# A change to a kernel

A Trainium2 kernel in raw Bass. Each change is traced through the code before it is run; then its result is given, and at the end why.

## The inputs

From the reference program:

~~~python
kernel_name = 'mk_xattn_ffn_d1_seqx_r2_94b504'
~~~

The reference program's inputs, by name, type and shape:

~~~text
x: float32 [32, 256, 512]
ctx_1024: float32 [32, 256, 512]
mask_BxS2_bf1: bool [32, 256]
mask_BxSxS2_bk0: bool [32, 256, 256]
L0_xattn_Wq: float32 [512, 512]
L0_xattn_Wk: float32 [512, 512]
L0_xattn_Wv: float32 [512, 512]
L0_xattn_Wo: float32 [512, 512]
L0_ffn_tile_sigs: float32 [8, 32]
L0_ffn_W: float32 [8, 512, 512]
L0_ffn_b: float32 [8, 512]
~~~

## The kernel

This version passes the check below. Parts that the changes do not touch are left out, as marked.

~~~python
from contextlib import ExitStack
import numpy as np
import concourse.bass as bass
from concourse import mybir
F32 = mybir.dt.float32
F32R = mybir.dt.float32r
I32 = mybir.dt.int32
U32 = mybir.dt.uint32
U8 = mybir.dt.uint8
U16 = mybir.dt.uint16
BF16 = mybir.dt.bfloat16
ALU = mybir.AluOpType
ACT = mybir.ActivationFunctionType
AX = mybir.AxisListType
P = 128
B, S, DM = 32, 256, 512
H, DH = 16, 32
KC = DM // P
HG = P // DH
BK = 64
# ... lines 21 to 26 left out
NE, DP = 8, 32
PB = P // B
NR = (S + NE * (PB - 1)) // PB
# ... lines 30 to 35 left out
def wait_alone(eng, sem, value, passed):
    wait(eng, sem, value)
    if not isinstance(value, int):
        eng.sem_inc(passed, 1)
def wait(eng, sem, value):
    if isinstance(value, int) and value <= 0:
        return
    eng.wait_ge(sem, value)
# ... lines 44 to 66 left out
        self.groups = B // nb
# ... lines 68 to 85 left out
        self.groups = B // self.nb
        self.tiles = self.groups * self.c
def kernel_program(nc, x, x_t, ctx_t, mask, pad, wq, wk, wv, wo, sigs_t, wf, bf, ident_d, choose_d, slots_d, place_d, pe_t, out):
    x1 = nc.dram_tensor("x1_scratch", (B * S, DM + 2), F32, kind="Internal").ap()
    top = ExitStack()
    with top:
        def sb(name, shape, dt=F32, stack=top):
            return stack.enter_context(nc.sbuf_tensor(name, shape, dt))
        def sem(name):
            return top.enter_context(nc.semaphore(name))
        pS = top.enter_context(nc.psum_tensor("pS", [P, 2, 2 * 512], F32))
        pT = top.enter_context(nc.psum_tensor("pT", [P, 2, 512], F32))
        pA = top.enter_context(nc.psum_tensor("pA", [P, 2, 512], F32))
        ident = sb("ident", [P, P])
        neg_half = sb("neg_half", [P, 1])
        gather_rows = sb("gather_rows", [P, NR], I32)
        scatter_rows = sb("scatter_rows", [P, NR], I32)
        expert_of = sb("expert_of", [1, NR], I32)
# ... lines 104 to 109 left out
        bias_all = sb("bias_all", [P, NE, DM])
# ... lines 111 to 145 left out
        SHORT = h = Short()
# ... lines 147 to 182 left out
        cnt_i = sb("cnt_i", [P, 2, NE], I32, prep)
        cnt = sb("cnt", [P, NE], F32, prep)
        cnt_upto = sb("cnt_upto", [P, NE, NE], F32, prep)
        starts = sb("starts", [P, NE], F32, prep)
        match = sb("match", [P, 2, 2, PB * NR], BF16, prep)
        rows_f = sb("rows_f", [P, 2, NR], F32, prep)
        expert_f = sb("expert_f", [1, NR, NE - 1], F32, prep)
        started = sb("started", [1, NR], F32, prep)
# ... lines 191 to 198 left out
        h.y_mom = sb("y_mom", [P, 2, 2], F32, st)
        st.close()
        c_before, c_expert, c_first, c_upto, c_batch, c_pos = columns(choose, CHOOSE)
# ... lines 202 to 214 stand in the diff
            sp.dma_start(part_of(t, 1).bitcast(F32).rearrange("p (c n) -> p c n", c=KC),
                         wf[t].rearrange("(c p) n -> p c n", p=P)).then_inc(wf_loaded[t], 16)
# ... lines 217 to 225 stand in the diff
        ident_loaded = sem("ident_loaded")
        ones_set = sem("ones_set")
        half_set = sem("half_set")
# ... lines 229 to 236 left out
        bias_loaded = sem("bias_loaded")
# ... lines 238 to 246 left out
        x_loaded = [sem(f"x_loaded_{r}") for r in range(2 * SHORT.c)]
# ... lines 248 to 278 left out
        y_stored = [sem(f"y_stored_{b}") for b in range(2)]
# ... lines 280 to 318 left out
        def load_expert_set(sp, experts):
            for t in experts:
                load_expert(sp, t)
        def load_bias(sp):
            sp.dma_start(bias_all[:].rearrange("p t n -> p (t n)"),
                         bf.rearrange("(a t) n -> a (t n)", a=1).broadcast_to([P, NE * DM])).then_inc(bias_loaded, 16)
        def full_sync(sp, f):
            c = f.c
            def load_x(g, q):
# ... lines 328 to 331 left out
                sp.dma_start(f.x_sb[:, q, :], x[bass.ds(row, P), :]).then_inc(all_x_loaded[q], 16)
# ... lines 333 to 342 left out
            def load_mask(g):
                b0 = first_batch(g)
                wait_alone(sp, all_bias_ready, g * c, sync_passed)
                for n in range(f.nbk):
                    sp.dma_start(f.mask_u8[:, :, n, :],
                                 mask[f.first_block + n, :, bass.ds(b0, f.nb)].rearrange("p b q k -> p (b q) k"))\
                        .then_inc(all_mask_in, 16)
                sp.dma_start(f.pad_u8[:], pad[:, bass.ds(b0, f.nb)].rearrange("p b q -> p (b q)")).then_inc(all_mask_in, 16)
            def store_y(i, q):
                row = sp.snap(i * (c * P) + q * P) if not isinstance(i, int) else i * c * P + q * P
                sp.wait_ge(y_ready, i * c + q + 1)
                sp.dma_start(x1[bass.ds(row, P), :], f.y_sb[:, q % 2, :]).then_inc(y_stored[q % 2], 16)
# ... lines 355 to 363 left out
            with sp.Fori(1, f.groups) as i:
                group(i)
            sp.wait_ge(all_kt_done, f.groups * f.nt)
# ... lines 367 to 373 stand in the diff
            c = f.c
            def ctx_low(g):
                wait(pool, all_ctx_hi_ready, g + 1)
                pool.tensor_tensor(f.ctx_lo[:].rearrange("p c s k -> p s c k"), f.ctx_raw[:],
                                   f.ctx_hi[:].bitcast(F32).rearrange("p c s k -> p s c k"), ALU.subtract)\
                    .then_inc(all_ctx_lo_ready, 1)
            def rstd(g, q):
                n = g * c + q
                wait_alone(pool, all_mom_ready, n + 1, pool_passed)
                pool.tensor_scalar(f.rstd[:, q, 0:1], f.mom[:, q, 1:2], EPS, None, ALU.add).then_inc(all_var_ready, 1)
# ... lines 384 to 386 left out
                pool.tensor_scalar(f.rstd[:, q, 2:3], f.mom[:, q, 0:1], f.rstd[:, q, 1:2], -1.0,
                                   ALU.mult, ALU.mult).then_inc(all_shift_ready, 1)
            def y_rstd(i, q):
# ... lines 390 to 393 left out
                pool.tensor_scalar(f.y_mom[:, q % 2, 1:2], f.y_mom[:, q % 2, 1:2], EPS, None, ALU.add).then_inc(y_var_ready, 1)
                pool.wait_ge(y_var_ready, n + 1)
                pool.tensor_tensor(y[:, DM + 1:DM + 2], f.y_mom[:, q % 2, 1:2], neg_half[:], ALU.pow).then_inc(y_ready, 1)
            def mask_bias(g):
                wait_alone(pool, all_mask_in, 16 * (f.nbk + 1) * (g + 1), pool_passed)
                pool.tensor_scalar(f.pad_big[:], f.pad_u8[:], BIG, None, ALU.mult).then_inc(all_pad_ready, 1)
                wait(pool, all_s_drained, g * (c * f.nbk))
                wait_alone(pool, all_pad_ready, g + 1, pool_passed)
                for q in range(c):
                    pool.tensor_scalar(f.bias[:, q].rearrange("p n k -> p (n k)"),
                                       f.mask_u8[:, q].rearrange("p n k -> p (n k)"),
                                       f.pad_big[:, q:q + 1], -BIG, ALU.mult, ALU.add).then_inc(all_bias_ready, 1)
# ... lines 406 to 409 left out
                mask_bias(i)
                for q in range(c):
                    y_rstd(i, q)
# ... lines 413 to 419 stand in the diff
            def ctx_high(g):
                act.wait_ge(all_ctx_loaded, 16 * f.slots * (g + 1))
                wait(act, all_v_done, f.nt * g)
                act.copy(f.ctx_hi[:].rearrange("p c s k -> p s c k"), f.ctx_raw[:]).then_inc(all_ctx_hi_ready, 1)
            def xt_high(g, q):
                act.wait_ge(all_xt_done, g * c + q + 1)
                act.copy(f.xt_hi[:, :, q * P:(q + 1) * P], pT[:, q % 2, :].rearrange("p (c n) -> p c n", c=KC))\
                    .then_inc(all_xt_hi_ready, 1)
            def k_copy(g, t):
                act.wait_ge(all_k_done, g * f.nt + t + 1)
                act.copy(f.k_sb[:], pA[:, a_banks("K0")[0], :]).then_inc(all_a_drained[a_banks("K0")[0]], 1)
            def kt_copy(g, t):
                if isinstance(g, int) and g == 0:
# ... lines 433 to 435 left out
                for h in range(HG):
                    r = slice(h * DH, (h + 1) * DH)
                    src = pA[r, b, :].rearrange("p (c s k) -> p c s k", c=KC, s=2)
                    for s in range(2):
                        ins = act.copy(f.kd[r, 2 * t + s, :, (h % 2) * BK:(h % 2 + 1) * BK], src[:, :, s, :])
                ins.then_inc(all_a_drained[b], 1)
            def v_copy(g):
                for t in range(f.nt):
                    act.wait_ge(all_v_done, g * f.nt + t + 1)
                    src = pA[:, a_banks("V0")[0], :].rearrange("p (r e c) -> p r e c", r=H // 2, e=2)
                    for s in range(2):
                        for e in range(2):
                            ins = act.copy(f.vd[e * BK:(e + 1) * BK, 2 * t + s, :, e * DH:(e + 1) * DH],
                                           src[s * BK:(s + 1) * BK, :, e, :])
                    ins.then_inc(all_a_drained[a_banks("V0")[0]], 1)
            def q_copy(g, m):
                act.wait_ge(all_q_done, g * KC + m + 1)
                b = a_banks(f"Q{m}")[0]
                act.copy(f.qt[:, m, :], pA[:, b, 0:c * P]).then_inc(all_a_drained[b], 1)
# ... lines 455 to 464 left out
            def normalise(g, q):
                n = g * c + q
                wait(act, all_shift_ready, n + 1)
                wait(act, all_xt_done, n + 1 - c)
                act.activation(f.xn[:, q, :], f.x_sb[:, q, :], ACT.Identity, bias=f.rstd[:, q, 2:3],
                               scale=f.rstd[:, q, 1:2]).then_inc(all_xn_ready, 1)
            def ot_high(i, q):
                act.wait_ge(all_ot_done, i * c + q + 1)
                wait(act, op_done, i * c + q)
                act.copy(f.ot_hi[:].rearrange("p c n -> p (c n)"), pT[:, q % 2, :]).then_inc(ot_hi_ready, 1)
            def group(i):
                ctx_high(i)
                for q in range(c):
                    normalise(i, q)
# ... lines 479 to 487 left out
                    exps(i, q)
                    pt_copy(i, q)
                    ot_high(i, q)
# ... lines 491 to 497 stand in the diff
            dve.memset(f.kd[:], 0.0).then_inc(all_zeroed, 1)
            dve.memset(f.vd[:], 0.0).then_inc(all_zeroed, 1)
            def moments(g, q):
                n = g * c + q
# ... lines 502 to 506 left out
            def xt_low(g, q):
                dve.wait_ge(all_xt_hi_ready, g * c + q + 1)
                t = slice(q * P, (q + 1) * P)
                dve.tensor_tensor(f.xt_lo[:, :, t], pT[:, q % 2, :].rearrange("p (c n) -> p c n", c=KC),
                                  f.xt_hi[:, :, t].bitcast(F32), ALU.subtract).then_inc(all_t_drained[q % 2], 2)
            def mask_scores(i, q):
# ... lines 513 to 515 left out
                for k in range(f.nbk):
# ... lines 517 to 519 left out
                    dve.tensor_tensor(f.s_sb[:, k, :].rearrange("p (h k) -> p h k", h=H),
                                      pS[:, ring, :].rearrange("p (h k) -> p h k", h=H),
                                      f.bias[:, q, k:k + 1, :].broadcast_to([P, H, BK]), ALU.add).then_inc(all_s_drained, 1)
# ... lines 523 to 525 left out
            def shift_scores(i, q):
                dve.wait_ge(all_max_ready, i * c + q + 1)
                for k in range(f.nbk):
                    t = f.s_sb[:, k, :].rearrange("p (h k) -> p h k", h=H)
                    dve.scalar_tensor_tensor(t, f.row[:, q % 2, 0, :].unsqueeze(2).broadcast_to([P, H, BK]), FLOOR, t,
                                             ALU.max, ALU.subtract).then_inc(all_shifted, 1)
            def row_sums(i, q):
# ... lines 533 to 535 left out
                dve.tensor_reduce(f.row[:, q % 2, 1, :], t, AX.XY, ALU.add).then_inc(all_sum_ready, 1)
# ... lines 537 to 555 left out
            def residual(i, q):
                b, _ = f.output_read(i, q)
                dve.wait_ge(op_done, i * c + q + 1)
                wait(dve, y_stored[q % 2], 16 * (i * (c // 2) + q // 2))
                dve.tensor_tensor(f.y_sb[:, q % 2, 0:DM], pA[:, b, :], f.x_sb[:, q, :], ALU.add).then_inc(all_a_drained[b], 1)
# ... lines 561 to 578 left out
                    ot_low(i, q)
                    residual(i, q)
                    y_moments(i, q)
# ... lines 582 to 588 stand in the diff
                wait(pe, all_t_drained[b], f.t.before(i, name, b))
            def a_free(i, name):
                b = a_banks(name)[0]
# ... lines 592 to 596 left out
            def three(dst, lhs, rhs, k, last):
                for n, (a, b) in enumerate(((0, 0), (0, 1), (1, 0))):
                    mm = pe.matmul(dst, lhs[a], rhs[b], start=(k == 0 and n == 0), stop=(last and n == 2))
                return mm
            def transpose_x(i, q):
# ... lines 602 to 604 left out
                for k in range(KC):
                    mm = pe.transpose(pT[:, b, k * P:(k + 1) * P], f.xn[:, q, k * P:(k + 1) * P], ident[:])
# ... lines 607 to 710 left out
        def short_sync(sp, h):
# ... lines 712 to 728 left out
            def store_y(t):
                sp.wait_ge(y_ready, t + 1)
                sp.dma_start(x1[t * P:(t + 1) * P, :], h.y_sb[:, t % 2, :]).then_inc(y_stored[t % 2], 16)
# ... lines 732 to 749 left out
            def tiles():
# ... lines 751 to 756 left out
            def each_tile():
                for t in range(h.tiles):
                    g, q = divmod(t, h.c)
                    if q == 0 and g + 2 < h.groups:
                        load_ctx(g + 2)
                        load_xt(g + 2)
                    if q == 0 and g + 1 < h.groups:
                        load_mask(g + 1)
                    if 2 <= t and t + 6 < h.tiles:
                        load_x(t + 6)
                    if t >= 2:
                        store_y(t - 2)
                    if t == h.tiles - 5:
# ... lines 770 to 784 stand in the diff
        def short_gpsimd(pool, h):
            def ctx_low(g):
                pool.wait_ge(ctx_hi_ready, g + 1)
                pool.tensor_tensor(h.ctx_lo[:, g % 2].rearrange("p c s k -> p s c k"), h.ctx_raw[:],
                                   h.ctx_hi[:, g % 2].bitcast(F32).rearrange("p c s k -> p s c k"), ALU.subtract)\
                    .then_inc(ctx_lo_ready, 1)
            def xt_low(g):
                for k in range(KC):
                    pool.wait_ge(xt_hi_ready, KC * g + k + 1)
                    pool.tensor_tensor(h.xt_lo[:, k, :], h.xt_raw[:, k, :], h.xt_hi[:, k, :].bitcast(F32), ALU.subtract)\
                        .then_inc(xt_lo_ready, 1)
            def rstd(t):
# ... lines 797 to 799 left out
                pool.tensor_scalar(r[:, 0:1], h.mom[:, t % h.c, 1:2], EPS, None, ALU.add).then_inc(var_ready, 1)
# ... lines 801 to 803 left out
                pool.tensor_scalar(r[:, 2:3], r[:, 1:2], -SCALE, None, ALU.mult).then_inc(scale_ready, 1)
            def y_rstd(t):
# ... lines 806 to 808 left out
                pool.tensor_scalar(m[:, 1:2], m[:, 1:2], EPS, None, ALU.add).then_inc(y_var_ready, 1)
                pool.wait_ge(y_var_ready, t + 1)
                pool.tensor_tensor(y[:, DM + 1:DM + 2], m[:, 1:2], neg_half[:], ALU.pow).then_inc(y_ready, 1)
            def mask_bias(g):
                pool.wait_ge(mask_in, 32 * (g + 1))
                pool.tensor_scalar(h.pad_big[:], h.pad_u8[:], BIG, None, ALU.mult).then_inc(pad_ready, 1)
                wait(pool, s_drained, h.c * (g - 1))
                pool.wait_ge(pad_ready, g + 1)
                for q in range(h.c):
                    pool.tensor_scalar(h.bias[:, (h.c * g + q) % (2 * h.c), :], h.mask_u8[:, q, :],
                                       h.pad_big[:, q:q + 1], -BIG, ALU.mult, ALU.add).then_inc(bias_ready, 1)
# ... lines 820 to 837 left out
            def tiles():
                for t in range(h.tiles):
                    g, q = divmod(t, h.c)
                    if t >= 2:
                        y_rstd(t - 2)
                    if t + 2 < h.tiles:
                        rstd(t + 2)
                    if q == 1 and g + 1 < h.groups:
                        mask_bias(g + 1)
                    if t + 1 < h.tiles:
                        normalise_p(t + 1)
                    if q == 1 and g + 2 < h.groups:
# ... lines 850 to 858 stand in the diff
            def bank(b):
                return pS[:, 1, b * 512:(b + 1) * 512]
            def ctx_high(g):
                act.wait_ge(ctx_loaded, 16 * h.nb * (g + 1))
                wait(act, v_done, g - 1)
                act.copy(h.ctx_hi[:, g % 2].rearrange("p c s k -> p s c k"), h.ctx_raw[:]).then_inc(ctx_hi_ready, 1)
            def xt_high(g):
                act.wait_ge(xt_loaded, 16 * (g + 1))
                wait(act, q_done, KC * g)
                for k in range(KC):
                    act.copy(h.xt_hi[:, k, :], h.xt_raw[:, k, :]).then_inc(xt_hi_ready, 1)
            def k_copy(g):
                act.wait_ge(k_done, g + 1)
                act.copy(h.k_sb[:], bank(0)).then_inc(q_drained[0], 1)
            def kt_copy(g):
# ... lines 874 to 876 left out
                for j in range(HG):
                    r = slice(j * DH, (j + 1) * DH)
                    src = pS[r, 1, 512:1024].rearrange("p (c s k) -> p c s k", c=KC, s=2)
                    for s in range(2):
                        ins = act.copy(h.kd[r, g % 2, s, :, (j % 2) * BK:(j % 2 + 1) * BK], src[:, :, s, :])
                ins.then_inc(q_drained[1], 1)
            def v_copy(g):
                act.wait_ge(v_done, g + 1)
                src = bank(1).rearrange("p (r e c) -> p r e c", r=H // 2, e=2)
                for s in range(2):
                    for e in range(2):
                        ins = act.copy(h.vd[e * BK:(e + 1) * BK, g % 2, s, :, e * DH:(e + 1) * DH],
                                       src[s * BK:(s + 1) * BK, :, e, :])
                ins.then_inc(q_drained[1], 1)
            def q_copy(g, m):
                act.wait_ge(q_done, KC * g + m + 1)
                act.copy(h.qt[:, g % 2, m, :], bank(m % 2)).then_inc(q_drained[m % 2], 1)
# ... lines 894 to 898 left out
            def pt_copy(t):
                for b in range(2):
                    act.wait_ge(pt_done, 2 * t + b + 1)
                    act.copy(h.pt[:, 4 * b:4 * b + 4, :].rearrange("p r n -> p (r n)"), pT[:, b, :]).then_inc(p_copied, 1)
            def ot_high(t):
                act.wait_ge(pv_done, t + 1)
                wait(act, op_done, t)
                act.copy(h.ot_hi[:].rearrange("p c n -> p (c n)"), pA[:, 0, :]).then_inc(ot_hi_ready, 1)
            def w_high(n, raw, loaded, c):
                act.wait_ge(loaded, 16)
                act.copy(w_hi[n][:, c, :], raw[:, c * DM:(c + 1) * DM]).then_inc(w_hi_ready[n], 1)
# ... lines 910 to 912 left out
            act.dma_start(ident[:], ident_d).then_inc(ident_loaded, 16)
# ... lines 914 to 927 left out
            act.copy(w_hi["v"][:].rearrange("p c n -> p (c n)"), wv_raw[:]).then_inc(w_hi_ready["v"], 1)
# ... lines 929 to 931 left out
            act.copy(w_hi["o"][:].rearrange("p c n -> p (c n)"), wo_raw[:]).then_inc(w_hi_ready["o"], 1)
# ... lines 933 to 940 left out
            def tiles():
                for t in range(h.tiles):
                    g, q = divmod(t, h.c)
                    pt_copy(t)
                    if q == 1 and g + 2 < h.groups:
                        ctx_high(g + 2)
                    if q == 2 and g + 2 < h.groups:
                        xt_high(g + 2)
                    ot_high(t)
                    if t + 2 < h.tiles:
                        exps(t + 2)
                    if q == 0 and g + 1 < h.groups:
                        q_copy(g + 1, 1)
                        q_copy(g + 1, 2)
                    if q == 1 and g + 1 < h.groups:
                        q_copy(g + 1, 3)
                    if q == 2 and g + 1 < h.groups:
                        v_copy(g + 1)
                    if q == 2 and g + 2 < h.groups:
                        k_copy(g + 2)
# ... lines 961 to 969 stand in the diff
                r = t % (2 * h.c)
                dve.wait_ge(x_loaded[r], 16 * (t // (2 * h.c) + 1))
                dve.bn_stats(h.stat[:, t % 2, :], h.x_sb[:, r, :]).then_inc(stat_ready, 1)
# ... lines 973 to 975 left out
            def mask_scores(t):
# ... lines 977 to 979 left out
                dve.tensor_tensor(h.s_sb[:, t % h.c, :].rearrange("p (h k) -> p h k", h=H),
                                  pS[:, 0, :].rearrange("p (h k) -> p h k", h=H),
                                  h.bias[:, t % (2 * h.c):t % (2 * h.c) + 1, :].broadcast_to([P, H, BK]), ALU.add)\
# ... lines 983 to 988 left out
                dve.scalar_tensor_tensor(p, h.row[:, t % h.c, 0, :].unsqueeze(2).broadcast_to([P, H, BK]), FLOOR, p,
                                         ALU.max, ALU.subtract).then_inc(shifted, 1)
            def row_sums(t):
                row = h.row[:, t % h.c]
                dve.wait_ge(exp_ready, t + 1)
                dve.tensor_reduce(row[:, 1, :], h.s_sb[:, t % h.c, :].rearrange("p (h k) -> p h k", h=H),
                                  AX.X, ALU.add).then_inc(sum_ready, 1)
# ... lines 996 to 1004 left out
            def residual(t):
                dve.wait_ge(op_done, t + 1)
                wait(dve, y_stored[t % 2], 16 * (t // 2))
# ... lines 1008 to 1016 left out
            def done(ins):
                step[0] += 1
                ins.then_inc(rv, 1)
                dve.wait_ge(rv, step[0])
            def low(n, raw):
                dve.wait_ge(w_hi_ready[n], 1)
                dve.tensor_tensor(w_lo[n][:].rearrange("p c n -> p (c n)"), raw[:],
                                  w_hi[n][:].rearrange("p c n -> p (c n)").bitcast(F32), ALU.subtract)\
                    .then_inc(w_lo_ready[n], 1)
# ... lines 1026 to 1049 left out
            for c in range(KC):
                part = wq_raw[:, c * DM:(c + 1) * DM]
                dve.scalar_tensor_tensor(part, pT[:, 0, :], -1.0 / DM, part, ALU.mult, ALU.add).then_inc(wq_centred, 1)
# ... lines 1053 to 1081 left out
            dve.tensor_scalar(short_flag[:], pA[0:1, 1, 300:301], 0.0, None, ALU.is_equal).then_inc(flag_ready, 1)
            mask_scores(0)
            dve.wait_ge(rp, 3)
            done(dve.tensor_scalar(rows_f[:, 0, :], pT[:, 1, NR:2 * NR], c_batch, None, ALU.add))
            done(dve.tensor_scalar(rows_f[:, 1, :], pT[:, 1, 0:NR], -float(OOB), float(OOB), ALU.mult, ALU.add))
            done(dve.tensor_copy(gather_rows[:], rows_f[:, 0, :]))
            done(dve.tensor_tensor(scatter_rows[:], rows_f[:, 0, :], rows_f[:, 1, :], ALU.add))
# ... lines 1089 to 1091 left out
            def tiles():
                for t in range(h.tiles):
                    if t + 1 < h.tiles:
                        row_sums(t + 1)
                    if t + 2 < h.tiles:
                        mask_scores(t + 2)
                    if t > 0:
                        residual(t - 1)
                    ot_low(t)
                    if t > 0:
# ... lines 1102 to 1110 stand in the diff
                for n, (a, b) in enumerate(((0, 0), (0, 1), (1, 0))):
                    mm = pe.matmul(dst, lhs[a], rhs[b], start=(k == 0 and n == 0), stop=(k == KC - 1 and n == 2))
                return mm
# ... lines 1114 to 1116 left out
            def keys(part, g, k):
                return part[:, g % 2, k].rearrange("p s k -> p (s k)")
# ... lines 1119 to 1210 left out
            pe.matmul(pA[:, 1, 128:128 + NE], c_before, oh[1], start=False, stop=True).then_inc(rp, 1)
# ... lines 1212 to 1215 left out
            pe.matmul(pA[0:1, 1, 300:301], early[:], ones[:, 0:1], start=True, stop=True).then_inc(early_sum, 1)
# ... lines 1217 to 1227 left out
            def tiles():
                for t in range(h.tiles):
                    g, q = divmod(t, h.c)
                    transpose_p(t)
                    if t + 2 < h.tiles:
# ... lines 1233 to 1236 left out
                    if q == 0 and g + 1 < h.groups:
                        project_q(g + 1, 1)
                        project_q(g + 1, 2)
                    if q == 1 and g + 1 < h.groups:
                        project_q(g + 1, 3)
                    if q == 2 and g + 1 < h.groups:
                        project_v(g + 1)
                    if q == 2 and g + 2 < h.groups:
                        project_k(g + 2)
                    if q == 3 and g + 2 < h.groups:
                        transpose_k(g + 2)
# ... lines 1248 to 1253 stand in the diff
                    eng.wait_ge(x_loaded[r], 16)
                eng.wait_ge(ident_loaded, 16)
                eng.wait_ge(zeroed, 4)
                eng.wait_ge(bias_ready, SHORT.c)
                eng.wait_ge(mom_ready, 3)
                eng.wait_ge(scale_ready, 2)
                eng.wait_ge(ctx_lo_ready, 2)
                eng.wait_ge(xt_lo_ready, 2 * KC)
                eng.wait_ge(w_lo_ready["k"], KC)
                eng.wait_ge(w_lo_ready["q"], KC)
                eng.wait_ge(w_lo_ready["v"], 1)
                eng.wait_ge(w_lo_ready["o"], 1)
                eng.wait_ge(q_drained[0], 5)
                eng.wait_ge(q_drained[1], 5)
                eng.wait_ge(s_done, 2)
                eng.wait_ge(shifted, 2)
                eng.wait_ge(exp_ready, 2)
                eng.wait_ge(p_ready, 1)
                eng.wait_ge(rv, MATCHED + 7)
            def either(eng, short_part, full_part):
                eng.wait_ge(flag_ready, 1)
                short = eng.value_load(short_flag[0:1, 0:1], min_val=0, max_val=1)
                with eng.If(short == 1):
                    short_part()
                with eng.Else():
                    prologue_over(eng)
                    full_part(eng, FULL)
            @block.sync
            def _(sp):
                either(sp, short_sync(sp, SHORT), full_sync)
# ... lines 1284 to 1446 stand in the diff
    ang = (pos * div).astype(np.float32)
    pe = np.zeros((S, DP), np.float32)
    pe[:, 0::2] = np.sin(ang)
    pe[:, 1::2] = np.cos(ang)
    return np.ascontiguousarray(pe.T)
def route_tables():
    p = np.arange(P)
    before = (p[:, None] < p[None, :]).astype(np.float32)
    slot = np.concatenate([PB * np.arange(NR) + i for i in range(PB)])
    place = np.stack([(p // B == i) for i in range(PB)]).astype(np.float32)
    upto = (np.arange(NE)[None, :] < np.arange(NE)[:, None]).astype(np.float32)
    rows = lambda v: np.broadcast_to(np.asarray(v, np.float32)[None, :], (P, len(v)))
    choose = np.concatenate([before, rows(np.arange(NE) - NE), rows(np.arange(NE) - 2 * NE), rows(upto.reshape(-1)),
                             (S * (p % B))[:, None], np.stack([p, P + p], axis=1)], axis=1)
    slots = np.concatenate([rows(slot), rows(np.arange(NR))], axis=1)
# ... lines 1462 to 1500 left out
~~~

## The check

Each version is built for the chip and then run in the instruction-level simulator with its race detector on. The run must end, and the outputs must be finite and agree with the reference within bounds. A version can fail by a data race, a semaphore race, a deadlock, NaN or inf, wrong values, a read of memory that it has not written, or a refusal by the build. The simulator fills memory that was never written with NaN and refuses most reads of bytes that still belong to an earlier tile.

## Change 1, to the kernel above

~~~diff
--- before.py
+++ after.py
@@ -202,13 +202,12 @@
         c_slot, c_block = columns(slots, SLOTS)
         attn_stack.close()
         wf_hl = sb("wf_hl", [P, NE, 2 * KC * DM], F32R)
-        EARLY = (0, 1, 2, 4, 5)
-        POOL_LOW = EARLY[:4]
-        LATE = (6, 7, 3)
+        FIRST_FREE, LATER_FREE, LAST_FREE = (0, 1, 2, 4, 5), (6, 7), (3,)
         wf_loaded = [sem(f"wf_loaded_{t}") for t in range(NE)]
         wf_hi_ready = [sem(f"wf_hi_ready_{t}") for t in range(NE)]
         wf_lo_pool = sem("wf_lo_pool")
         wf_lo_dve = sem("wf_lo_dve")
+        wf_lo_ready = sem("wf_lo_ready")
         def part_of(t, n):
             return wf_hl[:, t, n * KC * DM:(n + 1) * KC * DM]
         def load_expert(sp, t):
@@ -217,9 +216,11 @@
         def expert_high(act, t):
             act.wait_ge(wf_loaded[t], 16)
             act.copy(part_of(t, 0), part_of(t, 1).bitcast(F32)).then_inc(wf_hi_ready[t], 1)
-        def expert_low(eng, t):
+        def expert_low(eng, t, first=0, last=KC - 1):
             eng.wait_ge(wf_hi_ready[t], 1)
-            return eng.tensor_tensor(part_of(t, 1), part_of(t, 1).bitcast(F32), part_of(t, 0).bitcast(F32), ALU.subtract)
+            part = slice(first * DM, (last + 1) * DM)
+            return eng.tensor_tensor(part_of(t, 1)[:, part], part_of(t, 1)[:, part].bitcast(F32),
+                                     part_of(t, 0)[:, part].bitcast(F32), ALU.subtract)
         mask_loaded = sem("mask_loaded")
         chosen_loaded = sem("chosen_loaded")
         slots_loaded = sem("slots_loaded")
@@ -367,7 +368,7 @@
             sp.wait_ge(all_q_done, f.groups * KC)
             sp.wait_ge(all_v_done, f.groups * f.nt)
             sp.wait_ge(op_done, f.groups * c)
-            load_expert_set(sp, (0, 1, 2, 4, 5, 6, 7, 3))
+            load_expert_set(sp, FIRST_FREE + LATER_FREE + LAST_FREE)
             for b in range(2):
                 sp.wait_ge(y_stored[b], 16 * f.groups * c // 2)
         def full_gpsimd(pool, f):
@@ -413,7 +414,7 @@
             group(0)
             with pool.Fori(1, f.groups) as i:
                 group(i)
-            for t in POOL_LOW:
+            for t in (0, 1):
                 expert_low(pool, t).then_inc(wf_lo_pool, 1)
         def full_scalar(act, f):
             c = f.c
@@ -491,7 +492,7 @@
             group(0)
             with act.Fori(1, f.groups) as i:
                 group(i)
-            for t in EARLY:
+            for t in FIRST_FREE + LATER_FREE + LAST_FREE:
                 expert_high(act, t)
         def full_vector(dve, f):
             c = f.c
@@ -582,7 +583,8 @@
             group(0)
             with dve.Fori(1, f.groups) as i:
                 group(i)
-            expert_low(dve, 5).then_inc(wf_lo_dve, 1)
+            for t in (2, 4, 5, 6, 7):
+                expert_low(dve, t).then_inc(wf_lo_dve, 1)
         def full_tensor(pe, f):
             c = f.c
             def t_free(i, name, b):
@@ -770,15 +772,15 @@
                         sp.wait_ge(kt_done, h.groups)
                         sp.wait_ge(q_done, KC * h.groups)
                         sp.wait_ge(v_done, h.groups)
-                        load_expert_set(sp, EARLY)
+                        load_expert_set(sp, FIRST_FREE)
                     if t == h.tiles - 2:
                         sp.wait_ge(s_done, h.tiles)
                         sp.wait_ge(s_drained, h.tiles)
-                        load_expert_set(sp, LATE[:2])
+                        load_expert_set(sp, LATER_FREE)
                 store_y(h.tiles - 2)
                 store_y(h.tiles - 1)
                 sp.wait_ge(op_done, h.tiles)
-                load_expert_set(sp, LATE[2:])
+                load_expert_set(sp, LAST_FREE)
                 for b in range(2):
                     sp.wait_ge(y_stored[b], 16 * h.tiles // 2)
             return tiles
@@ -850,9 +852,15 @@
                         ctx_low(g + 2)
                     if q == 2 and g + 2 < h.groups:
                         xt_low(g + 2)
-                    if g == h.groups - 1:
-                        expert_low(pool, POOL_LOW[q]).then_inc(wf_lo_pool, 1)
+                    if t == h.tiles - 2:
+                        for c in range(KC):
+                            ins = expert_low(pool, 0, c, c)
+                        ins.then_inc(wf_lo_pool, 1)
+                expert_low(pool, 1, 0, 0)
+                expert_low(pool, 1, 1, 1)
                 y_rstd(h.tiles - 2)
+                expert_low(pool, 1, 2, 2)
+                expert_low(pool, 1, 3, 3).then_inc(wf_lo_pool, 1)
                 y_rstd(h.tiles - 1)
             return tiles
         def short_scalar(act, h):
@@ -961,9 +969,13 @@
                     if q == 3 and g + 2 < h.groups:
                         kt_copy(g + 2)
                         q_copy(g + 2, 0)
-                    if g == h.groups - 1:
-                        expert_high(act, EARLY[q])
-                expert_high(act, EARLY[4])
+                    if t == h.tiles - 3:
+                        expert_high(act, 0)
+                    if t == h.tiles - 2:
+                        expert_high(act, 1)
+                        expert_high(act, 2)
+                for t in (4, 5, 6, 7, 3):
+                    expert_high(act, t)
             return tiles
         def short_vector(dve, h):
             def moments(t):
@@ -1102,9 +1114,11 @@
                         y_moments(t - 1)
                     if t + 3 < h.tiles:
                         moments(t + 3)
+                expert_low(dve, 2).then_inc(wf_lo_dve, 1)
                 residual(h.tiles - 1)
                 y_moments(h.tiles - 1)
-                expert_low(dve, EARLY[4]).then_inc(wf_lo_dve, 1)
+                for t in (4, 5, 6, 7):
+                    expert_low(dve, t).then_inc(wf_lo_dve, 1)
             return tiles
         def short_tensor(pe, h):
             def three(dst, lhs, rhs, k):
@@ -1248,6 +1262,139 @@
                         project_q(g + 2, 0)
                 project_o(h.tiles - 1)
             return tiles
+        R = 6
+        xg = sb("xg", [P, R, DM + 2])
+        xb = sb("xb", [P, 2, DM])
+        xn2 = sb("xn2", [P, 2, DM])
+        x2_hi = sb("x2_hi", [P, 2, DM], F32R)
+        x2_lo = sb("x2_lo", [P, 2, DM], F32R)
+        y2 = sb("y2", [P, 3, DM])
+        xb_ready = sem("xb_ready")
+        gathered = [sem(f"gathered_{r}") for r in range(R)]
+        xn2_ready = sem("xn2_ready")
+        x2t_done = sem("x2t_done")
+        x2_hi_ready = sem("x2_hi_ready")
+        x2_lo_ready = sem("x2_lo_ready")
+        f_done = sem("f_done")
+        y2_ready = sem("y2_ready")
+        scattered = [sem(f"scattered_{r}") for r in range(R)]
+        def experts_gpsimd(pool):
+            last_row = pool.to_reg(B * S - 1)
+            def gather(j):
+                r = j % R
+                wait(pool, y2_ready, j + 1 - R)
+                pool.indirect_dma_start(xg[:, r, :], None, x1,
+                                        bass.IndirectOffsetOnAxis(ap=gather_rows[:, j:j + 1], axis=0))\
+                    .then_inc(gathered[r], 16)
+            def scatter(j):
+                pool.wait_ge(y2_ready, j + 1)
+                pool.indirect_dma_start(out, bass.IndirectOffsetOnAxis(ap=scatter_rows[:, j:j + 1], axis=0),
+                                        y2[:, j % 3, :], None, bounds_check=last_row, oob_is_err=False)\
+                    .then_inc(scattered[j % R], 16)
+            for b in range(2):
+                pool.wait_ge(y_stored[b], 16 * SHORT.tiles // 2)
+            for j in range(R - 1):
+                gather(j)
+            for j in range(NR):
+                if j + R - 1 < NR:
+                    gather(j + R - 1)
+                scatter(j)
+            for r in range(R):
+                pool.wait_ge(scattered[r], 16 * len(range(r, NR, R)))
+        def experts_scalar(act):
+            def high(j):
+                act.wait_ge(x2t_done, j + 1)
+                wait(act, f_done, j - 1)
+                act.copy(x2_hi[:, j % 2, :], pT[:, j % 2, :]).then_inc(x2_hi_ready, 1)
+            for j in range(NR):
+                high(j)
+        def experts_vector(dve):
+            def add_bias(j):
+                e = dve.value_load(expert_of[0:1, j:j + 1], min_val=0, max_val=NE - 1)
+                dve.tensor_tensor(xb[:, j % 2, :], xg[:, j % R, 0:DM],
+                                  bias_all[:, bass.ds(e, 1), :].rearrange("p a n -> p (a n)"), ALU.add)\
+                    .then_inc(xb_ready, 1)
+            def normalise(j):
+                r = j % R
+                wait(dve, x2t_done, j - 1)
+                dve.wait_ge(gathered[r], 16 * (j // R) + 16)
+                dve.tensor_scalar(xn2[:, j % 2, :], xg[:, r, 0:DM], xg[:, r, DM:DM + 1], xg[:, r, DM + 1:DM + 2],
+                                  ALU.subtract, ALU.mult).then_inc(xn2_ready, 1)
+            def low(j):
+                dve.wait_ge(x2_hi_ready, j + 1)
+                dve.tensor_tensor(x2_lo[:, j % 2, :], pT[:, j % 2, :], x2_hi[:, j % 2, :].bitcast(F32), ALU.subtract)\
+                    .then_inc(x2_lo_ready, 1)
+            def finish(j):
+                dve.wait_ge(f_done, j + 1)
+                if j >= 3:
+                    dve.wait_ge(scattered[(j - 3) % R], 16 * ((j - 3) // R) + 16)
+                dve.wait_ge(xb_ready, j + 1)
+                dve.tensor_tensor(y2[:, j % 3, :], pA[:, j % 2, :], xb[:, j % 2, :], ALU.add).then_inc(y2_ready, 1)
+            dve.wait_ge(bias_loaded, 16)
+            dve.wait_ge(wf_lo_pool, 2)
+            dve.wait_ge(wf_lo_dve, 5)
+            dve.sem_inc(wf_lo_ready, 3)
+            normalise(0)
+            low(0)
+            normalise(1)
+            add_bias(0)
+            for j in range(NR):
+                if j + 1 < NR:
+                    low(j + 1)
+                if j + 2 < NR:
+                    normalise(j + 2)
+                if j == 0:
+                    expert_low(dve, 3).then_inc(wf_lo_ready, NE - 3)
+                finish(j)
+                if j + 1 < NR:
+                    add_bias(j + 1)
+        def experts_tensor(pe):
+            def at(k, n):
+                return R * k + n, n % R, k + n // R
+            def is_block(k, n):
+                return not isinstance(k, int) or 0 <= R * k + n < NR
+            def transpose(k, n):
+                j, r, turn = at(k, n)
+                pe.wait_ge(xn2_ready, j + 1)
+                wait(pe, x2_lo_ready, j - 1)
+                for c in range(KC):
+                    mm = pe.transpose(pT[:, r % 2, c * P:(c + 1) * P], xn2[:, r % 2, c * P:(c + 1) * P], ident[:])
+                mm.then_inc(x2t_done, 1)
+            def expert(k, n):
+                j, r, turn = at(k, n)
+                e = pe.value_load(expert_of[0:1, bass.ds(j, 1)], min_val=0, max_val=NE - 1)
+                pe.wait_ge(wf_lo_ready, e + 1)
+                return e
+            def product(k, n, e):
+                j, r, turn = at(k, n)
+                wait(pe, y2_ready, j - 1)
+                pe.wait_ge(x2_lo_ready, j + 1)
+                hi, lo = x2_hi[:, r % 2, :], x2_lo[:, r % 2, :]
+                for c in range(KC):
+                    for m, (a, part) in enumerate(((hi, 0), (hi, 1), (lo, 0))):
+                        o = (part * KC + c) * DM
+                        w = wf_hl[:, bass.ds(e, 1), o:o + DM].rearrange("p a n -> p (a n)")
+                        mm = pe.matmul(pA[:, r % 2, :], a[:, c * P:(c + 1) * P], w,
+                                       start=(c == 0 and m == 0), stop=(c == KC - 1 and m == 2))
+                mm.then_inc(f_done, 1)
+            def body(k, n):
+                first = isinstance(k, int) and R * k + n == 0
+                if first:
+                    transpose(k, n + 1)
+                if is_block(k, n):
+                    e = expert(k, n)
+                if is_block(k, n + 1) and not first:
+                    transpose(k, n + 1)
+                if is_block(k, n):
+                    product(k, n, e)
+            turns = (NR - 5 - 1) // R
+            for n in range(-1, R):
+                body(0, n)
+            with pe.Fori(1, turns) as k:
+                for n in range(R):
+                    body(k, n)
+            for n in range(NR + 1 - R * turns):
+                body(turns, n)
         with nc.Block() as block:
             def prologue_over(eng):
                 for r in range(3):
@@ -1284,163 +1431,19 @@
             @block.gpsimd
             def _(pool):
                 either(pool, short_gpsimd(pool, SHORT), full_gpsimd)
+                experts_gpsimd(pool)
             @block.scalar
             def _(act):
                 either(act, short_scalar(act, SHORT), full_scalar)
+                experts_scalar(act)
             @block.vector
             def _(dve):
                 either(dve, short_vector(dve, SHORT), full_vector)
+                experts_vector(dve)
             @block.tensor
             def _(pe):
                 either(pe, short_tensor(pe, SHORT), full_tensor)
-        R = 6
-        xg = sb("xg", [P, R, DM + 2])
-        xb = sb("xb", [P, 2, DM])
-        xn2 = sb("xn2", [P, 2, DM])
-        x2_hi = sb("x2_hi", [P, 2, DM], F32R)
-        x2_lo = sb("x2_lo", [P, 2, DM], F32R)
-        y2 = sb("y2", [P, 3, DM])
-        wf_lo_ready = sem("wf_lo_ready")
-        xb_ready = sem("xb_ready")
-        gathered = [sem(f"gathered_{r}") for r in range(R)]
-        xn2_ready = sem("xn2_ready")
-        x2t_done = sem("x2t_done")
-        x2_hi_ready = sem("x2_hi_ready")
-        x2_lo_ready = sem("x2_lo_ready")
-        f_done = sem("f_done")
-        y2_ready = sem("y2_ready")
-        scattered = [sem(f"scattered_{r}") for r in range(R)]
-        def at(k, n):
-            return R * k + n, n % R, k + n // R
-        def blocks(eng, body):
-            turns = (NR - 5 - 1) // R
-            for n in range(-5, R):
-                body(0, n)
-            with eng.Fori(1, turns) as k:
-                for n in range(R):
-                    body(k, n)
-            for n in range(NR + 1 - R * turns):
-                body(turns, n)
-        def is_block(k, n):
-            return not isinstance(k, int) or 0 <= R * k + n < NR
-        with nc.Block() as block:
-            @block.gpsimd
-            def _(pool):
-                last_row = pool.to_reg(B * S - 1)
-                def gather(j):
-                    r = j % R
-                    wait(pool, y2_ready, j + 1 - R)
-                    pool.indirect_dma_start(xg[:, r, :], None, x1,
-                                            bass.IndirectOffsetOnAxis(ap=gather_rows[:, j:j + 1], axis=0))\
-                        .then_inc(gathered[r], 16)
-                def scatter(j):
-                    pool.wait_ge(y2_ready, j + 1)
-                    pool.indirect_dma_start(out, bass.IndirectOffsetOnAxis(ap=scatter_rows[:, j:j + 1], axis=0),
-                                            y2[:, j % 3, :], None, bounds_check=last_row, oob_is_err=False)\
-                        .then_inc(scattered[j % R], 16)
-                for j in range(R - 1):
-                    gather(j)
-                for j in range(NR):
-                    if j + R - 1 < NR:
-                        gather(j + R - 1)
-                    scatter(j)
-                for r in range(R):
-                    pool.wait_ge(scattered[r], 16 * len(range(r, NR, R)))
-            @block.scalar
-            def _(act):
-                def high(k, n):
-                    j, r, turn = at(k, n)
-                    act.wait_ge(x2t_done, j + 1)
-                    wait(act, f_done, j - 1)
-                    act.copy(x2_hi[:, r % 2, :], pT[:, r % 2, :]).then_inc(x2_hi_ready, 1)
-                def body(k, n):
-                    if is_block(k, n + 1):
-                        high(k, n + 1)
-                for t in LATE:
-                    expert_high(act, t)
-                blocks(act, body)
-            @block.vector
-            def _(dve):
-                def add_bias(k, n):
-                    j, r, turn = at(k, n)
-                    e = dve.value_load(expert_of[0:1, bass.ds(j, 1)], min_val=0, max_val=NE - 1)
-                    dve.tensor_tensor(xb[:, r % 2, :], xg[:, r, 0:DM],
-                                      bias_all[:, bass.ds(e, 1), :].rearrange("p a n -> p (a n)"), ALU.add)\
-                        .then_inc(xb_ready, 1)
-                def normalise(k, n):
-                    j, r, turn = at(k, n)
-                    wait(dve, x2t_done, j - 1)
-                    dve.wait_ge(gathered[r], 16 * turn + 16)
-                    dve.tensor_scalar(xn2[:, r % 2, :], xg[:, r, 0:DM], xg[:, r, DM:DM + 1], xg[:, r, DM + 1:DM + 2],
-                                      ALU.subtract, ALU.mult).then_inc(xn2_ready, 1)
-                def low(k, n):
-                    j, r, turn = at(k, n)
-                    dve.wait_ge(x2_hi_ready, j + 1)
-                    dve.tensor_tensor(x2_lo[:, r % 2, :], pT[:, r % 2, :], x2_hi[:, r % 2, :].bitcast(F32), ALU.subtract)\
-                        .then_inc(x2_lo_ready, 1)
-                def finish(k, n):
-                    j, r, turn = at(k, n)
-                    dve.wait_ge(f_done, j + 1)
-                    if is_block(k, n - 3):
-                        _, r3, turn3 = at(k, n - 3)
-                        dve.wait_ge(scattered[r3], 16 * turn3 + 16)
-                    dve.wait_ge(xb_ready, j + 1)
-                    dve.tensor_tensor(y2[:, r % 3, :], pA[:, r % 2, :], xb[:, r % 2, :], ALU.add).then_inc(y2_ready, 1)
-                def body(k, n):
-                    if is_block(k, n + 1):
-                        low(k, n + 1)
-                    if is_block(k, n + 2):
-                        normalise(k, n + 2)
-                    if isinstance(k, int) and R * k + n == 0:
-                        expert_low(dve, LATE[1])
-                        expert_low(dve, LATE[2]).then_inc(wf_lo_ready, NE - 3)
-                    if is_block(k, n):
-                        finish(k, n)
-                    if is_block(k, n + 1):
-                        add_bias(k, n + 1)
-                dve.wait_ge(bias_loaded, 16)
-                dve.wait_ge(wf_lo_pool, 4)
-                dve.sem_inc(wf_lo_ready, 3)
-                dve.wait_ge(wf_lo_dve, 1)
-                expert_low(dve, LATE[0])
-                blocks(dve, body)
-            @block.tensor
-            def _(pe):
-                def transpose(k, n):
-                    j, r, turn = at(k, n)
-                    pe.wait_ge(xn2_ready, j + 1)
-                    wait(pe, x2_lo_ready, j - 1)
-                    for c in range(KC):
-                        mm = pe.transpose(pT[:, r % 2, c * P:(c + 1) * P], xn2[:, r % 2, c * P:(c + 1) * P], ident[:])
-                    mm.then_inc(x2t_done, 1)
-                def expert(k, n):
-                    j, r, turn = at(k, n)
-                    e = pe.value_load(expert_of[0:1, bass.ds(j, 1)], min_val=0, max_val=NE - 1)
-                    pe.wait_ge(wf_lo_ready, e + 1)
-                    return e
-                def product(k, n, e):
-                    j, r, turn = at(k, n)
-                    wait(pe, y2_ready, j - 1)
-                    pe.wait_ge(x2_lo_ready, j + 1)
-                    hi, lo = x2_hi[:, r % 2, :], x2_lo[:, r % 2, :]
-                    for c in range(KC):
-                        for m, (a, part) in enumerate(((hi, 0), (hi, 1), (lo, 0))):
-                            o = (part * KC + c) * DM
-                            w = wf_hl[:, bass.ds(e, 1), o:o + DM].rearrange("p a n -> p (a n)")
-                            mm = pe.matmul(pA[:, r % 2, :], a[:, c * P:(c + 1) * P], w,
-                                           start=(c == 0 and m == 0), stop=(c == KC - 1 and m == 2))
-                    mm.then_inc(f_done, 1)
-                def body(k, n):
-                    first = isinstance(k, int) and R * k + n == 0
-                    if first:
-                        transpose(k, n + 1)
-                    if is_block(k, n):
-                        e = expert(k, n)
-                    if is_block(k, n + 1) and not first:
-                        transpose(k, n + 1)
-                    if is_block(k, n):
-                        product(k, n, e)
-                blocks(pe, body)
+                experts_tensor(pe)
 def position_table():
     pos = np.arange(S, dtype=np.float32)[:, None]
     div = np.exp(np.arange(0, DP, 2, dtype=np.float32) * np.float32(-np.log(10000.0) / DP))
~~~

### Trace

1. The diff in order.
 - Expert order: EARLY, POOL_LOW and LATE become FIRST_FREE (0,1,2,4,5), LATER_FREE (6,7), LAST_FREE (3). `wf_lo_ready` is created earlier.
 - `expert_low` takes a chunk range of `part_of(t, 1)` and `part_of(t, 0)`.
 - Full path: SP loads the same order. GpSimd lows 0,1; ACT highs all eight; DVE lows 2,4,5,6,7.
 - Short path: SP load points are unchanged. GpSimd lows 0 and 1 in chunks, ACT highs all eight, DVE lows 2, then 4..7.
 - The expert stage's buffers and semaphores move before the Block, and its bodies become functions called after `either(...)` in the first Block. The second Block disappears.
 - DVE, ACT and GpSimd expert loops are plain Python; PE keeps `Fori`, starting from n = -1.

2. Chunk arithmetic. Chunk c gives columns c*512 to (c+1)*512 of a 2048-column part; the default 0..3 gives 0 to 2048. Source and destination have equal shape, in SBUF and 4-byte, legal for DVE and GpSimd. For experts 0 and 1 the four chunks cover everything once. Only the last chunk increments. Each Q7 core starts its next share after finishing its own, as the Trainium skill's GPSIMD page says, and completion joins all eight, so the last increment covers the earlier chunks.

3. Counts for `wf_lo_pool` and `wf_lo_dve`. Short: GpSimd increments once for expert 0 and once for expert 1, giving 2; DVE increments for 2,4,5,6,7, giving 5. Full: 2 and 5. The waits are `wf_lo_pool, 2` and `wf_lo_dve, 5`, both met exactly. `sem_inc(wf_lo_ready, 3)` then admits e = 0,1,2. `expert_low(dve, 3)` adds NE-3 = 5, giving 8, which admits 3..7. The low parts of 4..7 are finished before the first 3, so no expert is admitted early.

4. Could the short tail deadlock? There are 64 tiles (8192 rows / 128). With c = 4, SP loads the first set at t = 59, after K, Q and V are done; the last of these projections belong to group 14's iterations or earlier. ACT highs 0 at the end of t = 61, and 1 and 2 at the end of t = 62. GpSimd lows 0 at the end of t = 62, after `y_rstd(60)` and `normalise_p(63)`, so nothing ACT needs for t = 62 or 63 stands behind it. DVE lows 2 before `residual(63)`; ACT's high of 2 precedes only `pt_copy(63)` and needs the t = 59 load. ACT's high of 3 needs SP's `op_done, 64`, which needs `ot_high(63)`, already issued. SP's `store_y(63)` needs GpSimd's `y_rstd(63)`, whose inputs do not depend on expert 3. No cycle.

5. What did the removed Block boundary order? x1 first. The gathers read rows written by SP's stores. `pool.wait_ge(y_stored[b], 16 * SHORT.tiles // 2)` is 512 for each b; 32 stores of 16 reach exactly 512. Only the full total means all data landed, as the Trainium skill's DMA page requires. The full path has the same 64 tiles. Closed for DRAM.

6. Index tables. `gather_rows` and `scatter_rows` are written by DVE through `done`, which waits on `rv`, before the tile loops. The final y stores follow DVE's residuals and moments, hence the writes. `expert_of` is read on PE after `transpose(0, 0)` waited for `xn2_ready` 1, a DVE increment placed after the whole prologue. Its own writer is in the omitted lines, but `prologue_over` counts `rv` to MATCHED+7.

7. New buffers overlapping old attention storage: xg, xb, xn2, x2_hi, x2_lo, y2. Their allocation order after `wf_hl` is unchanged, so addresses are not pushed by another allocation. The first write is the gather into xg, after all y stores. xn2 follows `gathered[0]`; x2_hi follows `x2t_done`; xb follows a gather; y2 follows `f_done`. On the short path every attention compute read feeds some y store, so these writes are ordered after it.

8. PSUM. PE's first expert write goes to pT bank 0 after `xn2_ready` 1. ACT's pT copies were already consumed by PE before the last output product. In the full path `ot_low` on DVE precedes `normalise(0)`. The first product writes pA bank 0 after `x2_lo_ready` 1; ACT's `ot_high` read precedes `op_done`, and DVE's last pA residual is earlier in its FIFO. In steady state product j waits `y2_ready` j-1 before reusing bank j%2. transpose j waits `x2_lo_ready` j-1, and that DVE low itself followed ACT's high of the same bank. No shared-bank access is left open.

9. Expert loop by hand. NR = (256+24)//4 = 70. PE turns = 64//6 = 10: ints n = -1..5, k = 1..9, then j = 60..70, with j = 70 rejected. The dropped n = -5..-2 did nothing. DVE at j = 0: low(1) needs transpose(1), which PE issues before expert(0); then normalise(2), low of 3, finish(0), add_bias(1). At j = 35: finish needs scatter 32 on slot 2, value 16*5+16 = 96, the sixth use. At j = 69: scatter 66, slot 0, value 192. j%3 agrees with (j%6)%3. ACT's high(2) waits `f_done` 1, reached before DVE's low(2) at j = 1. Gather 6 waits `y2_ready` 1, so slot 0 is free. Final scatter waits are 12 or 11 increments of 16.

10. Do the earlier highs overwrite live attention data? Formerly ACT's highs of 6,7,3 ran after the boundary. Now they write `part_of(t, 0)` inside it. For 6 and 7 in the short path they follow `s_drained` 64 and ACT's own `pv_done` 64; still live are ot_hi/ot_lo, Wo, x_sb, y_sb, y_stat and y_mom. For 3, `op_done` 64 has passed; y_sb may still be in use. In the full path all three follow `op_done`. SP's loads into part 1 of the same experts were already made at these points. Which attention tensors lie under part 0 of 3, 6 and 7 is decided by omitted allocation lines; nothing printed places a live one there. This stays the main uncertainty.

11. Forecast. Semaphore totals, PSUM reuse and DRAM ordering close on printed lines. The riskiest new access by the lost boundary is the gather of x1, closed by `pool.wait_ge(y_stored[b], 16 * SHORT.tiles // 2)`. The residual risk is a data race from ACT's early high of 3, 6 or 7 under hidden addresses. A pass is the likelier result.

Verdict before the run: it passes the check (chance of passing: 70 in 100).

### Result

The version passed the check. It also gave the right result on a Trainium2 chip.

## Why change 1 passed

A near version deadlocked:

~~~text
DeadlockException: Deadlock detected!
simulate(): machine quiescent with 6 timeline(s) still parked — deadlock:
  Core 0: PE waits for DVE, DVE waits for ACT, ACT waits for PE.
  The program has branches, so an instruction said to be still to come may never run.
  Core 0: PE is stuck at I-13449 (EventSemaphore, just before kernel.py:1349): wf_lo_ready (Sem116) is 1 and must be >= 2. DVE I-6375 (TensorTensor, kernel.py:222) would add 1, but comes 32 instructions after I-6298, where DVE is stuck; 6 more instructions would add to it.
[cut]
~~~

From that version to this one (the hunks that bear on the fault; 7 others are left out):

~~~diff
--- before.py
+++ after.py
@@ -212,16 +214,12 @@
             sp.dma_start(part_of(t, 1).bitcast(F32).rearrange("p (c n) -> p c n", c=KC),
                          wf[t].rearrange("(c p) n -> p c n", p=P)).then_inc(wf_loaded[t], 16)
-        def expert_high(act, t, c):
-            if c == 0:
-                act.wait_ge(wf_loaded[t], 16)
-            part = slice(c * DM, (c + 1) * DM)
-            act.copy(part_of(t, 0)[:, part], part_of(t, 1)[:, part].bitcast(F32)).then_inc(wf_hi_ready[t], 1)
-        def expert_low(dve, t, c):
-            dve.wait_ge(wf_hi_ready[t], c + 1)
-            part = slice(c * DM, (c + 1) * DM)
-            ins = dve.tensor_tensor(part_of(t, 1)[:, part], part_of(t, 1)[:, part].bitcast(F32),
-                                    part_of(t, 0)[:, part].bitcast(F32), ALU.subtract)
-            if c == KC - 1:
-                ins.then_inc(wf_lo_ready, 1)
+        def expert_high(act, t):
+            act.wait_ge(wf_loaded[t], 16)
+            act.copy(part_of(t, 0), part_of(t, 1).bitcast(F32)).then_inc(wf_hi_ready[t], 1)
+        def expert_low(eng, t, first=0, last=KC - 1):
+            eng.wait_ge(wf_hi_ready[t], 1)
+            part = slice(first * DM, (last + 1) * DM)
+            return eng.tensor_tensor(part_of(t, 1)[:, part], part_of(t, 1)[:, part].bitcast(F32),
+                                     part_of(t, 0)[:, part].bitcast(F32), ALU.subtract)
         mask_loaded = sem("mask_loaded")
         chosen_loaded = sem("chosen_loaded")
@@ -1296,7 +1309,4 @@
             for j in range(NR):
                 high(j)
-                t, c = divmod(KC + j, KC)
-                if t < NE:
-                    expert_high(act, t, c)
         def experts_vector(dve):
             def add_bias(j):
@@ -1322,4 +1332,7 @@
                 dve.tensor_tensor(y2[:, j % 3, :], pA[:, j % 2, :], xb[:, j % 2, :], ALU.add).then_inc(y2_ready, 1)
             dve.wait_ge(bias_loaded, 16)
+            dve.wait_ge(wf_lo_pool, 2)
+            dve.wait_ge(wf_lo_dve, 5)
+            dve.sem_inc(wf_lo_ready, 3)
             normalise(0)
             low(0)
@@ -1331,10 +1344,9 @@
                 if j + 2 < NR:
                     normalise(j + 2)
+                if j == 0:
+                    expert_low(dve, 3).then_inc(wf_lo_ready, NE - 3)
                 finish(j)
                 if j + 1 < NR:
                     add_bias(j + 1)
-                t, c = divmod(KC + j, KC)
-                if t < NE:
-                    expert_low(dve, t, c)
         def experts_tensor(pe):
             def at(k, n):
~~~

The expert stage could most easily have hung at PE's `pe.wait_ge(wf_lo_ready, e + 1)`. Here `e` is read from `expert_of`, so the waited value depends on the routing, not on the block number.

The version lowers every expert before DVE needs any product. DVE waits for `wf_lo_pool, 2` and `wf_lo_dve, 5`, adds 3, and at j = 0 runs `expert_low(dve, 3).then_inc(wf_lo_ready, NE - 3)` before `finish(0)`. The total is 3 + 5 = 8, enough for any e up to 7. Before that lowering, DVE depends on PE only through the transposes of blocks 0 and 1: `low(0)` and `low(1)` need them by way of ACT, and `normalise(2)` waits for `x2t_done` 1. PE issues `transpose(k, n + 1)` for block 1 ahead of `expert(0, 0)`.

The near version tied lowering to block number: one chunk after each `finish(j)`, with expert 1 complete only after j = 3. The message shows `wf_lo_ready` at 1 with PE needing 2: PE met expert 1 sooner. The next transpose stands behind that wait, ACT's `high` needs the transpose, and DVE waits for ACT, likely in `low(j + 1)`. The missing increment comes 32 instructions later on DVE. The rule comes from code and message: an in-order engine cannot supply an increment placed behind a wait that needs it.

The trace in hindsight. The forecast was right. Steps 3 and 9 decided it: the total of 8, and `transpose(1)` ahead of `expert(0)`. Step 9 also placed the lowering of expert 3 before `finish(0)`. Neither step asked what happens when routing makes `e` advance faster than j, so the facts that close this risk were listed but not joined into an argument.

Step 4 is false at "precedes only `pt_copy(63)`": ACT's high of 2 also precedes `ot_high(63)`. The conclusion stands, since that high needs only the load issued at t = 59.

Step 10 rested on left-out allocation lines. The pass settles the doubt about early highs of 3, 6 and 7 for the simulated run, and the chip run gave right values. Step 6 left the writer of `expert_of` to omitted lines. Recounted and right: 70 blocks, 10 turns, 96, 192, 512.

To carry over. When weight preparation is interleaved with a block loop, check each data-dependent wait at the earliest block where routing can require it, and confirm that its increment does not stand behind work that needs that same block.
